# A change to a kernel

A Trainium2 kernel in raw Bass. Each change is traced through the code before it is run; then its result is given, and at the end why.

## The inputs

From the reference program:

~~~python
kernel_name = 'mk_adj_resnorm_d2_adj_r2_0a8c50'
~~~

The reference program's inputs, by name, type and shape:

~~~text
x: float32 [8, 1024, 512]
adj: float32 [8, 1024, 1024]
L0_gnn_mean_relation: float32 [4]
L0_gnn_precision_relation: float32 [4]
L0_gnn_W: float32 [4, 128, 512]
L1_gnn_router_w: float32 [512, 4]
L1_gnn_router_b: float32 [4]
L1_gnn_expert_w: float32 [4, 512, 512]
L1_gnn_bn_gamma: float32 [4, 512]
L1_gnn_bn_beta: float32 [4, 512]
~~~

## The kernel

This version passes the check below. Parts that the changes do not touch are left out, as marked.

~~~python
from contextlib import ExitStack
import concourse.bass as bass
from concourse import mybir
ALU = mybir.AluOpType
ACT = mybir.ActivationFunctionType
F32 = mybir.dt.float32
F16 = mybir.dt.float16
I32 = mybir.dt.int32
AX_X = mybir.AxisListType.X
P = 128
LN_EPS = 1e-5
BN_EPS = 1e-5
SUM_SCALE = 2.0 ** 60
X_SCALE = 2.0 ** 4
W0_SCALE = 2.0 ** 8
ADJ_SCALE = 2.0 ** 10
X1_SCALE = 2.0 ** 8
OUT_EPS = LN_EPS * X1_SCALE ** 2
Z_SCALE = 2.0
W_SCALE = 2.0 ** 8
SOLO = 2
OTHERS = (0, 1, 3)
COLUMN = {0: 0, 1: 1, 3: 2, 2: 3}
ADJ_RING = 3
X_RING = 10
RING = 6
Z_LAG = 9
O_LAG = 13
def wait(eng, sem, value):
    if value > 0:
        eng.wait_ge(sem, value)
def gnn_program(nc, x, adj, mean_rel, prec_rel, w0, router_w, router_b, expert_w, gamma, beta, x1_spill,
                out_spill, w_planes, out):
    NB, NR, D = x.shape
    NK = mean_rel.shape[0]
    E = expert_w.shape[0]
    T = NR // P
    C = D // P
    G = 4
    HALF = NR // 2
    TILES = NB * T
    KW = D // NK
    LAST = TILES + O_LAG + 2
    KEPT = TILES - O_LAG - 1
    assert KEPT == TILES - 2 * T + 2
    assert T == 8 and C == 4 and NK == 4 and HALF == 512 and KW == P and E == 4
    with ExitStack() as ctx:
        def sb(name, shape, dt=F32):
            return ctx.enter_context(nc.sbuf_tensor(name, shape, dt))
        def sem(name):
            return ctx.enter_context(nc.semaphore(name))
        def sems(name, n):
            return [sem(f"{name}{i}") for i in range(n)]
        adj_in = sb("adj_in", [P, ADJ_RING, NR])
        x_in = sb("x_in", [P, X_RING, D])
        adjT = sb("adjT", [P, 2, 2, T, NR], F16)
        x1p = sb("x1p", [P, 2, 2, T, D], F16)
        w_sel = sb("w_sel", [P, 2, C, D], F16)
        w0T = sb("w0T", [P, 2, C, D], F16)
        x_turn = sb("x_turn", [P, 2, 2, 2, C, P], F16)
        adj_cut = sb("adj_cut", [P, 2, 2, NR], F16)
        wgt = sb("wgt", [P, 2, NK - 1, NR])
        zT = sb("zT", [P, 2, 2, C, HALF], F16)
        o_stage = sb("o_stage", [P, 2, HALF])
        ident = sb("ident", [P, P])
        ones = sb("ones", [1, P])
        ones_h = sb("ones_h", [P, 2], F16)
        neg_mu = sb("neg_mu", [P, NK])
        two_var = sb("two_var", [P, NK])
        root = sb("root", [P, NK])
        spread_of = sb("spread_of", [P, NK])
        eps = sb("eps", [P, 3])
        minus_half = sb("minus_half", [P, T])
# ... lines 74 to 103 left out
        ps_t = ctx.enter_context(nc.psum_tensor("ps_t", [P, 2, 512], F32))
        ps_z = ctx.enter_context(nc.psum_tensor("ps_z", [P, 2, 512], F32))
        ps_h = ctx.enter_context(nc.psum_tensor("ps_h", [P, 2, 512], F32))
        ps_o = ctx.enter_context(nc.psum_tensor("ps_o", [P, 512], F32))
        ps_s = ctx.enter_context(nc.psum_tensor("ps_s", [P, 512], F32))
# ... lines 109 to 115 left out
        gauss_landed, router_landed, bn_landed = sem("gauss_landed"), sem("router_landed"), sem("bn_landed")
        pe_h, pe_z, pe_o = (sem(f"pe_{k}") for k in ("h", "z", "o"))
        pe_mean, pe_score, pe_w0, pe_hot, pe_back = (sem(f"pe_{k}") for k in ("mean", "score", "w0", "hot", "back"))
        act_sq, act_w, act_solo = (sem(f"act_{k}") for k in ("sq", "w", "solo"))
# ... lines 120 to 126 left out
            sem(f"dve_{k}") for k in ("tot", "ws", "rest", "y", "stat", "mv"))
        dve_z, dve_ostat, dve_omv, dve_sumT = (sem(f"dve_{k}") for k in ("z", "ostat", "omv", "sumT"))
        dve_routing, dve_route = sem("dve_routing"), sem("dve_route")
        pool_alpha, pool_gauss = sem("pool_alpha"), sem("pool_gauss")
        dve_w0, dve_wlo, dve_bn = sem("dve_w0"), sem("dve_wlo"), sem("dve_bn")
        dve_y2, dve_stat2, dve_mv2 = (sem(f"dve_{k}") for k in ("y2", "stat2", "mv2"))
        act_whi, pool_const, pool_nmr = sem("act_whi"), sem("pool_const"), sem("pool_nmr")
        pool_half, pool_var, pool_rstd = sem("pool_half"), sem("pool_var"), sem("pool_rstd")
        pool_as, pool_ah, pool_al = (sem(f"pool_{k}") for k in ("as", "ah", "al"))
        pool_xs, pool_xh, pool_xl = (sem(f"pool_{k}") for k in ("xs", "xh", "xl"))
        pool_neg, pool_x1, pool_1h, pool_1l = (sem(f"pool_{k}") for k in ("neg", "x1", "1h", "1l"))
        o_back, x1_back, y_stored = (sems(name, RING) for name in ("o_back", "x1_back", "y_stored"))
        xT, x_cut = x_turn[:, 0], x_turn[:, 1]
        def flat(tensor, names):
            return tensor.rearrange(f"p {names} -> p ({names})")
        PART = T * D // 2
        wgt_flat = flat(wgt[:], "a k n")
        adjT_flat = flat(adjT[:], "a h t n").bitcast(F32)
        x1p_flat = flat(x1p[:], "a h t n").bitcast(F32)
        zT_flat = flat(zT[:], "a h c n").bitcast(F32)
        def part(whole, i, at=0):
            return whole[:, at + i * PART:at + (i + 1) * PART]
        def parts(whole, i):
            return [part(whole, i), part(whole, i + 1)]
        r_mv = adj_in[:, 2, 0:8 * T].rearrange("p (i t s) -> p i t s", i=4, s=2)
        r_neg, r_std, r_nmr, r_lnv = (adj_in[:, 2, k * 4 * T:(k + 1) * 4 * T].rearrange("p (i t) -> p i t", i=4) for k in (2, 3, 4, 5))
        FIRST_KEPT = (TILES - T) % X_RING
        assert FIRST_KEPT + G == X_RING
        o_areas = [parts(wgt_flat, 1),
                   [part(wgt_flat, 0), flat(adj_cut[:], "a h n").bitcast(F32)],
                   [flat(x_turn[:], "s a h c n").bitcast(F32), flat(w0T[:], "a c n").bitcast(F32)],
                   parts(adjT_flat, 2),
                   parts(adjT_flat, 4),
                   [part(x1p_flat, 3), flat(w_sel[:], "a c n").bitcast(F32)]]
        y_areas = [None,
                   parts(adjT_flat, 0),
                   parts(x1p_flat, 0),
                   [part(flat(adj_in[:], "a n"), 0), part(x1p_flat, 2)],
                   parts(adjT_flat, 6),
                   parts(zT_flat, 0)]
        o_buf = [[h.rearrange("p (a c n) -> p a c n", a=2, c=C // 2) for h in o] for o in o_areas]
        y_buf = [[x_in[:, FIRST_KEPT:X_RING, :], x_in[:, 0:G, :]]] + [
            [h.rearrange("p (t n) -> p t n", t=G) for h in y] for y in y_areas[1:] + o_areas[2:4]]
        bn_a = o_stage[:, 1, 0:2 * NB * C * E]
        def o_chunk(i, k):
            return o_buf[i][k // 2][:, :, k % 2, :]
        def o_part(i, k, half, columns=slice(0, HALF)):
            return o_buf[i][k // 2][:, half, k % 2, columns]
        def o_rows(n, k, t):
            half, at = t // G, t % G
            return o_part(n % RING, k, half, slice(at * P, (at + 1) * P) if n == 0 else slice(at, HALF, G))
        def rows_of(x, n):
            return x.rearrange("b (g t p) n -> b g p t n" if n == 0 else "b (g p t) n -> b g p t n", g=2, p=P)[batch_of(n)]
        o_lines = out_spill.rearrange("b w r -> b (w r)").rearrange("b (h p a c n) -> b h p a c n", h=2, p=P, a=2, c=C // 2)
        def y_row(i, t):
            return y_buf[i][t // G][:, t % G, :]
        early_in = flat(adjT[:, 1], "h t n").bitcast(F32).rearrange("p (e n) -> p e n", e=E)
        late_in = flat(w_sel[:], "a c n").bitcast(F32)
        plane_buf = [flat(x1p[:, 1], "h t n").rearrange("p (e a n) -> p e a n", e=2, a=2),
                     flat(zT[:], "a h c n").rearrange("p (e a n) -> p e a n", e=2, a=2)]
        def planes(e):
            return plane_buf[e // 2][:, e % 2]
        def expert_in(e):
            return early_in[:, e, :] if e < E - 1 else late_in
        def expert_half(i):
            return i // 2, slice(i % 2 * C * D // 2, (i % 2 + 1) * C * D // 2)
        w0_banks = [ps_z[:, 0, :], ps_z[:, 1, :], ps_o[:], ps_s[:]]
        w0_in = wgt_flat[:, 3 * NR:3 * NR + NK * D].rearrange("p (k d) -> p k d", k=NK)
        ps_y = [ps_t[:, 0, :], ps_t[:, 1, :], ps_h[:, 0, :], ps_h[:, 1, :]]
        def batch_of(n):
            return NB - 1 - n if n < 2 else n - 2
        def landed(sems_, n):
            return sems_[n % RING], n // RING * 32 + (32 if n % RING else 0)
        END_ROWS = NB * T - G
        def even_rows(j):
            return (j + 1) // 2 if j <= END_ROWS else END_ROWS // 2 + j - END_ROWS
        def is_even(j):
            return j % 2 == 0 or j >= END_ROWS
        BY_POOL = (2, 5)
        DVE_COLS, ACT_COLS = slice(0, 2 * P), slice(2 * P, HALF)
        def affine_done(n):
            if n in BY_POOL:
                return pool_affine, C * (BY_POOL.index(n) + 2)
            return act_affine, C * (n + 1 - sum(m < n for m in BY_POOL))
        def landed_o(n):
            return o_back[n % RING], 32 if n < RING else 64 + (32 if n % RING else 0)
        def std_group(n, half):
            return n + 1 + (half if n == 0 else 1) + (half if n == NB - 1 else 0)
        def second_bank(u):
            return u > KEPT + 2 and u % 2 == 1
        FLUSH = TILES - T + Z_LAG
        def z_unit(n):
            if n <= Z_LAG + 2:
                return ((), (0,), (1, 2))[n - Z_LAG] if n >= Z_LAG else ()
            return range(n - Z_LAG, min(TILES, n - Z_LAG + 1))
        def o_units(n):
            u = n - O_LAG
            if n == FLUSH:
                return range(u, TILES - T)
            if FLUSH < n < TILES - T + O_LAG:
                return range(0)
            return range(max(0, u), min(TILES, u + 1))
        def z_ahead_of_o(n):
            return z_taken_first(n) or (n - O_LAG) % T == 0
        def z_taken_first(n):
            return n in (FLUSH - 1, TILES - 1 + Z_LAG)
        def ps_out(u):
            return ps_t[:, 0, :] if second_bank(u) else ps_o[:]
        def out_unit(u):
            half, k = u % T // G, u % G
            if u >= KEPT:
                return o_part(0 if u // T == NB - 1 else 1, k, half)
            return o_stage[:, k % 2, :]
        BN_VAR, BN_DONE, BN_ALL = 16, 21, 23
        block = ctx.enter_context(nc.Block())
        @block.sync
        def _(sp):
# ... lines 244 to 246 left out
            def load_adj(m):
                wait(sp, act_solo, m - ADJ_RING + 1)
                sp.dma_start(adj_in[:, m % ADJ_RING, :], adj_tiles[m]).then_inc(adj_landed[m % ADJ_RING], 16)
            def load_x(m):
                if m >= X_RING:
                    pair = (m - X_RING) // 2
                    sp.wait_ge(x1_stored[pair % 5], 16 * (pair // 5 + 1))
                    sp.wait_ge(pool_1l, m - X_RING + 1)
                sp.dma_start(x_in[:, m % X_RING, :], x_tiles[m]).then_inc(x_landed[m % X_RING], 16)
            def turn_adj(m):
                b, t = m // T, m % T
                if m == T:
                    sp.wait_ge(dve_wlo, 2 * (E - 1))
                if t == 0:
                    wait(sp, pe_z, (b - 2) * T + G)
                if t == G:
                    wait(sp, pe_z, (b - 2) * T + T)
                sp.wait_ge(pool_al, m + 1)
                sp.dma_start_transpose(adjT[:, b % 2, :, :, t * P:(t + 1) * P].rearrange("p h t n -> p (h t) n"),
                                       flat(adj_cut[:, m % 2], "h n")).then_inc(adj_turned[m % 2], 16)
            def turn_x(m):
                wait(sp, pe_h, m - 1)
                sp.wait_ge(pool_xl, m + 1)
                sp.dma_start_transpose(xT[:, m % 2].rearrange("p h c n -> p (h c) n"),
                                       flat(x_cut[:, m % 2], "h c n")).then_inc(x_turned[m % 2], 16)
            def load_expert(e):
                sp.dma_start(expert_in(e).rearrange("p (c k) -> p c k", c=C),
                             expert_w.rearrange("e (c p) k -> e p c k", p=P)[e]).then_inc(experts_landed[e], 16)
            def fetch_o(n):
                i, b = n % RING, batch_of(n)
                if n == 1:
                    sp.wait_ge(dve_ws, NK * (TILES - 1))
                    for k in range(2):
                        sp.wait_ge(o_stored[k], KEPT // 2 * 16)
                        sp.dma_start(o_part(i, k, 0), o_lines[b, 0, :, 0, k, :]).then_inc(o_back[i], 16)
                elif 1 < n < NB:
                    if n == 2:
                        sp.wait_ge(pe_h, TILES)
                    elif n == 3:
                        sp.wait_ge(pe_z, TILES - T)
                    elif n == 4:
                        sp.wait_ge(pe_z, TILES)
                    elif n == 5:
                        sp.wait_ge(pe_o, TILES)
                    for k in range(2):
                        sp.wait_ge(o_stored[k], (b + 1) * T * 8)
                    if n >= RING:
                        for half in range(2):
                            sp.wait_ge(pe_back, (n - RING) * T + (half + 1) * G)
                            for h in range(2):
                                sp.dma_start(o_buf[i][h][:, half], o_lines[b, h, :, half]).then_inc(o_back[i], 16)
                        return
                    for h in range(2):
                        sp.dma_start(o_buf[i][h], o_lines[b, h]).then_inc(o_back[i], 16)
            def store_y(n):
                for g in range(2):
                    dst = rows_of(out, n)[g]
                    if n == NB - 1 and g == 1:
                        sp.wait_ge(dve_out, G // 2)
                        sp.dma_start(dst[:, 0:G // 2], y_buf[n][g][:, 0:G // 2]).then_inc(y_stored[n % RING], 16)
                        sp.wait_ge(act_out, G + G // 2)
                        sp.dma_start(dst[:, G // 2:G], y_buf[n][g][:, G // 2:G]).then_inc(y_stored[n % RING], 16)
                        continue
                    if n == NB - 2 and g == 1:
                        sp.wait_ge(act_out, G)
                    else:
                        sp.wait_ge(pool_out, n * T + (g + 1) * G - (G if n == NB - 1 else 0))
                    sp.dma_start(dst, y_buf[n][g]).then_inc(y_stored[n % RING], 16)
            def fetch_x1(n):
                i, b = n % RING, batch_of(n)
                if n >= RING:
                    sp.wait_ge(pe_back, (n - RING + 3) * T)
                elif n == 5:
                    sp.wait_ge(pe_o, TILES)
                elif n == 3:
                    sp.wait_ge(act_solo, TILES)
                elif n in (1, 2):
                    sp.wait_ge(pe_z, TILES - T)
                for pair in range(b * G, (b + 1) * G):
                    sp.wait_ge(x1_stored[pair % 5], 16 * (pair // 5 + 1))
                for g in range(2):
                    if n == 3 and g == 1:
                        sp.wait_ge(pe_z, TILES)
                    src = rows_of(x1_spill, n)[g]
                    sp.dma_start(y_buf[n][g], src).then_inc(x1_back[i], 16)
            sp.dma_start(two_var[:], prec_rel.rearrange("(o k) -> o k", o=1).broadcast_to([P, NK])).then_inc(gauss_landed, 16)
            load_adj(0)
            load_x(0)
            sp.dma_start(w0_in, w0.rearrange("n o d -> o n d")).then_inc(w0_landed, 16)
            load_adj(1)
            load_x(1)
            load_x(2)
            load_expert(0)
            turn_adj(0)
            turn_x(0)
            sp.dma_start(rw[:], router_w.rearrange("(c p) e -> p c e", p=P)).then_inc(router_landed, 16)
            sp.dma_start(rb[:], router_b.rearrange("(o e) -> o e", o=1)).then_inc(router_landed, 16)
            turn_x(1)
            for n in range(LAST):
                b, u = n // T, n - O_LAG
                if n % 2 == 0 and 0 <= n - 4 < TILES - T:
                    pair = (n - 4) // 2
                    sp.wait_ge(pool_x1, 2 * pair + 2)
                    at = 2 * pair % X_RING
                    sp.dma_start(x1_pairs[pair], x_in[:, at:at + 2, :]).then_inc(x1_stored[pair % 5], 16)
                if n + 2 < TILES:
                    load_adj(n + 2)
                if n + 3 < TILES:
                    load_x(n + 3)
                if u % T == 0 and 0 <= u < TILES:
                    m = u // T
                    if m == NB - 1:
                        for i in range(1, 3):
                            fetch_o(i)
                            fetch_x1(i)
                        fetch_o(3)
                    sp.wait_ge(dve_route, m + 1)
                    wait(sp, pe_o, u)
                    if u == 0:
                        sp.wait_ge(planes_stored, 16 * E)
                    e = sp.value_load(sc_int[0:1, m % 2:m % 2 + 1], min_val=0, max_val=E - 1)
                    sp.dma_start(w_sel[:], w_planes[e]).then_inc(w_landed, 16)
                if n in (3, 5, 7, 9):
                    e = (n - 3) // 2
                    sp.wait_ge(dve_wlo, 2 * e + 2)
                    sp.dma_start(w_planes[e].rearrange("p a c k -> p a (c k)"), planes(e)).then_inc(planes_stored, 16)
                if n + 1 < TILES:
                    turn_adj(n + 1)
                if 0 <= u - 1 < KEPT:
                    half, k = (u - 1) % T // G, (u - 1) % G
                    sp.wait_ge(act_o, u)
                    dst = o_lines[(u - 1) // T, k // 2, :, half, k % 2, :]
                    sp.dma_start(dst, o_stage[:, k % 2, :]).then_inc(o_stored[k % 2], 16)
                if n + 2 < TILES:
                    turn_x(n + 2)
                if n in (0, 2, 4):
                    load_expert(n // 2 + 1)
                if n == 7:
                    with nc.allow_non_contiguous_dma("two small transposed tables"):
                        for k in range(C):
                            sp.dma_start(gamT[:, :, k], gamma[:, k * P:(k + 1) * P].rearrange("e p -> p e")).then_inc(bn_landed, 16)
                            sp.dma_start(betT[:, :, k], beta[:, k * P:(k + 1) * P].rearrange("e p -> p e")).then_inc(bn_landed, 16)
            fetch_x1(3)
            for n in range(4, RING):
                fetch_o(n)
                fetch_x1(n)
            fetch_o(6)
            store_y(0)
            fetch_o(7)
            store_y(1)
            fetch_x1(6)
            store_y(2)
            fetch_x1(7)
            for n in range(3, NB):
                store_y(n)
            for i in range(RING):
                sp.wait_ge(y_stored[i], len(range(i, NB, RING)) * 32 + (16 if i == (NB - 1) % RING else 0))
        @block.gpsimd
        def _(pool):
            g = nc.gpsimd
            def cut_adj(m):
                tile, cut = adj_in[:, m % ADJ_RING, :], adj_cut[:, m % 2]
                pool.wait_ge(adj_landed[m % ADJ_RING], 16 * (m // ADJ_RING + 1))
                if m == 0:
                    pool.wait_ge(dve_as, 1)
                else:
                    g.tensor_scalar(tile, tile, ADJ_SCALE, 1.0, ALU.mult, ALU.mult).then_inc(pool_as, 1)
                    pool.wait_ge(pool_as, m)
                wait(pool, adj_turned[m % 2], 16 * (m // 2))
                g.tensor_scalar(cut[:, 0, :], tile, 1.0, 1.0, ALU.mult, ALU.mult).then_inc(pool_ah, 1)
                pool.wait_ge(pool_ah, m + 1)
                g.tensor_tensor(cut[:, 1, :], tile, cut[:, 0, :], ALU.subtract).then_inc(pool_al, 1)
            def cut_x(m):
                tile, cut = x_in[:, m % X_RING, :], x_cut[:, m % 2].rearrange("p h c n -> p h (c n)")
                pool.wait_ge(x_landed[m % X_RING], 16 * (m // X_RING + 1))
                g.tensor_scalar(tile, tile, X_SCALE, 1.0, ALU.mult, ALU.mult).then_inc(pool_xs, 1)
                pool.wait_ge(pool_xs, m + 1)
                wait(pool, x_turned[m % 2], 16 * (m // 2))
                g.tensor_scalar(cut[:, 0, :], tile, 1.0, 1.0, ALU.mult, ALU.mult).then_inc(pool_xh, 1)
                pool.wait_ge(pool_xh, m + 1)
                g.tensor_tensor(cut[:, 1, :], tile, cut[:, 0, :], ALU.subtract).then_inc(pool_xl, 1)
            def norm_pair(p):
# ... lines 429 to 437 left out
                for m in (2 * p, 2 * p + 1):
# ... lines 439 to 443 left out
                    if t == 0:
                        wait(pool, pe_z, (b - 1) * T)
                        if b == 1:
                            pool.wait_ge(planes_stored, 16 * E)
# ... lines 448 to 470 left out
            for n in range(TILES + 4):
                if n + 1 < TILES:
                    cut_adj(n + 1)
                if n + 2 < TILES:
                    cut_x(n + 2)
                if n % 2 == 1 and 0 <= n - 3 < TILES:
                    norm_pair((n - 3) // 2)
            smalls = [0]
            def minus_mean(n, first, last):
                at, even, odd = n % 4, slice(first, last, 2), slice(first + 1, last, 2)
                pool.wait_ge(dve_mv2, even_rows(n * T + last))
                g.tensor_scalar(r_neg[:, at, even], r_mv[:, at, even, 0], -1.0, 1.0, ALU.mult, ALU.mult).then_inc(pool_small, 1)
                pool.wait_ge(dve_y2, n * T + last)
                g.tensor_scalar(r_neg[:, at, odd], r_mv[:, at, odd, 0], -1.0 / D, 1.0, ALU.mult, ALU.mult).then_inc(pool_small, 1)
                smalls[0] += 2
                pool.wait_ge(pool_small, smalls[0])
            def minus_mean_over_std(n, first, last):
                at, rows = n % 4, slice(first, last)
                g.tensor_tensor(r_nmr[:, at, rows], r_neg[:, at, rows], r_std[:, at, rows], ALU.mult).then_inc(pool_nmr, 1)
            def norm_rows(n, rows):
                for t in rows:
                    row = y_row(n, t)
                    g.tensor_scalar(row, row, r_neg[:, n % 4, t:t + 1], r_std[:, n % 4, t:t + 1],
                                    ALU.add, ALU.mult).then_inc(pool_out, 1)
            def affine(n):
                i, b = n % RING, batch_of(n)
                for k in range(C):
                    block = o_part(i, k, 1) if n == 0 else o_chunk(i, k)
                    g.tensor_scalar(block, block, b_sb[:, b, k:k + 1],
                                    b_sb[:, b, C + k:C + k + 1], ALU.mult, ALU.add).then_inc(pool_affine, 1)
# ... lines 501 to 525 left out
        def _(act):
# ... lines 527 to 530 left out
            def load_spread(k):
                act.reg_load(spread[k], spread_of[0:1, k:k + 1].bitcast(I32))
            def square(n, k, to):
                s.activation(to, adj_in[:, n % ADJ_RING, :], ACT.Square, bias=neg_mu[:, k:k + 1],
                             scale=spread[k]).then_inc(act_sq, 1)
            def weigh_others(n):
                act.wait_ge(act_sq, NK * n + NK - 1)
                w = flat(wgt[:, n % 2], "k n")
                s.activation(w, w, ACT.Exp, scale=-1.0).then_inc(act_w, 1)
            def weigh_solo(n):
                act.wait_ge(act_sq, NK * n + NK)
                wait(act, dve_ws, NK * n - 1)
                s.activation(tot, adj_in[:, n % ADJ_RING, :], ACT.Exp, scale=-1.0).then_inc(act_solo, 1)
            def sum_reciprocal(m):
                act.wait_ge(dve_tot, 3 * m + 3)
                s.activation(tot, tot, ACT.Ln, scale=SUM_SCALE).then_inc(act_ln, 1)
                act.wait_ge(act_ln, m + 1)
                s.activation(tot, tot, ACT.Exp, scale=-1.0).then_inc(act_rec, 1)
            def take_z(n):
                for u in z_unit(n):
                    half, k = u % T // G, u % G
                    act.wait_ge(pe_z, u + 1)
                    if k == 0:
                        wait(act, pe_o, u - G)
                    if u == 0:
                        act.wait_ge(planes_stored, 16 * E)
                    s.activation(zT[:, 0, half, k, :], ps_z[:, u % 2, :], ACT.Copy,
                                 scale=Z_SCALE / (ADJ_SCALE * X1_SCALE)).then_inc(act_z, 1)
            def take_o(n):
                for u in o_units(n):
                    k = u % G
                    act.wait_ge(pe_o, u + 1)
                    if u >= KEPT:
                        act.wait_ge(dve_ws, NK * (TILES if u // T == NB - 1 else TILES - 1))
                        for j in range(2):
                            act.wait_ge(adj_turned[j], 16 * TILES // 2)
                    else:
                        wait(act, o_stored[k % 2], u // 2 * 16)
                        wait(act, dve_ostat, u - 1)
                    if u == TILES - 1:
                        act.wait_ge(dve_ostat, TILES)
                    s.activation(out_unit(u), ps_out(u), ACT.Copy).then_inc(act_o, 1)
            for n in range(LAST):
                if n < TILES:
                    wait(act, pool_as, n)
                    wait(act, dve_ws, NK * (n - 1))
                    if n == 1:
                        act.wait_ge(pe_w0, C)
                    if n == 0:
                        act.wait_ge(dve_as, 1)
                        act.wait_ge(pool_gauss, 2)
                    for j, k in enumerate(OTHERS):
                        if n == 0:
                            load_spread(k)
                        square(n, k, wgt[:, n % 2, j, :])
                if 1 <= n <= 2 * E:
                    e, part_ = expert_half(n - 1)
                    act.wait_ge(experts_landed[e], 16)
                    s.activation(planes(e)[:, 0, part_], expert_in(e)[:, part_], ACT.Copy, scale=W_SCALE).then_inc(act_whi, 1)
                if z_taken_first(n - 1):
                    take_z(n - 1)
                take_o(n - 1)
                if not z_taken_first(n - 1):
                    take_z(n - 1)
                if 0 <= n - 1 < TILES:
                    sum_reciprocal(n - 1)
                if n < TILES:
                    weigh_others(n)
                    act.wait_ge(pool_al, n + 1)
                    if n == 0:
                        load_spread(SOLO)
                    square(n, SOLO, adj_in[:, n % ADJ_RING, :])
                    weigh_solo(n)
                if n == 0:
                    for c in range(C):
                        act.wait_ge(pe_w0, c + 1)
                        s.activation(w0T[:, 0, c, :], w0_banks[c], ACT.Copy, scale=W0_SCALE).then_inc(act_w0, 1)
            act.wait_ge(dve_bn, BN_VAR)
            s.activation(e_lnv[:], e_sq[:], ACT.Ln, bias=eps_bn).then_inc(act_bn, 1)
            act.wait_ge(act_bn, 1)
            s.activation(e_sb[:, :, 0:C], e_lnv[:], ACT.Exp, scale=-0.5).then_inc(act_bn, 1)
            act.wait_ge(dve_bn, BN_DONE)
            def affine(n, chunks):
                i, b = n % RING, batch_of(n)
                if n == 1:
                    act.wait_ge(dve_bn, BN_ALL)
                if n < 2:
                    act.wait_ge(act_o, TILES)
                if n > 0:
                    act.wait_ge(*landed_o(n))
                for k in chunks:
                    block = o_part(i, k, 0, ACT_COLS) if n == 0 else o_chunk(i, k)
                    s.activation(block, block, ACT.Identity,
                                 bias=b_sb[:, b, C + k:C + k + 1], scale=b_sb[:, b, k:k + 1]).then_inc(act_affine, 1)
            def odd_squares(n, h):
                for t in (h * G + 1, h * G + 3):
                    k = n * G + t // 2
                    act.wait_ge(dve_y2, n * T + t + 1)
                    wait(act, act_ssq, k - 1)
                    s.activation(ps_z[:, k % 2, :], y_row(n, t), ACT.Square, bias=r_mv[:, n % 4, t, 0:1],
                                 scale=-float(D), accum_out=r_mv[:, n % 4, t, 1:2]).then_inc(act_ssq, 1)
            def norm(n, rows):
                for t in rows:
                    row = y_row(n, t)
                    s.activation(row, row, ACT.Identity, bias=r_nmr[:, n % 4, t:t + 1],
                                 scale=r_std[:, n % 4, t:t + 1]).then_inc(act_out, 1)
            lns = [0]
            def inverse_std(n, first, last):
                at = n % 4
                groups = [(slice(first, last), 1.0)]
                if n * T + last <= END_ROWS:
                    groups = [(slice(first, last, 2), 1.0), (slice(first + 1, last, 2), float(D) ** -3)]
                    act.wait_ge(act_ssq, n * G + last // 2)
                act.wait_ge(dve_mv2, even_rows(n * T + last))
                for rows, scale in groups:
                    s.activation(r_lnv[:, at, rows], r_mv[:, at, rows, 1], ACT.Ln, bias=eps_out, scale=scale).then_inc(act_lnv, 1)
                lns[0] += len(groups)
                act.wait_ge(act_lnv, lns[0])
                s.activation(r_std[:, at, first:last], r_lnv[:, at, first:last], ACT.Exp, scale=-0.5).then_inc(act_std, 1)
# ... lines 650 to 653 left out
            for n in range(2, NB + 1):
                ahead = n + 1 < NB and n + 1 not in BY_POOL
                if ahead:
                    affine(n + 1, (0, 1))
# ... lines 658 to 670 left out
        def _(dve):
# ... lines 672 to 678 left out
            def split_w0():
                for c in range(C):
                    dve.wait_ge(act_w0, c + 1)
                    v.scalar_tensor_tensor(out=w0T[:, 1, c, :], in0=w0_banks[c], scalar=W0_SCALE, in1=w0T[:, 0, c, :],
                                           op0=ALU.mult, op1=ALU.subtract).then_inc(dve_w0, 1)
                dve.wait_ge(router_landed, 32)
                dve.wait_ge(pool_const, 3)
                v.tensor_scalar(iota_f[:], iota_i[:], 1.0 / E, None, ALU.mult).then_inc(dve_w0, 1)
                dve.wait_ge(dve_w0, C)
                v.tensor_scalar(sc_place, iota_i[:], 1.0 / E, None, ALU.mult).then_inc(dve_w0, 1)
            done = [0]
            def then(ins):
                done[0] += 1
                ins.then_inc(dve_bn, 1)
                dve.wait_ge(dve_bn, done[0])
            def expert_shares():
                dve.wait_ge(pe_hot, 1)
                then(v.tensor_copy(hot[:], ps_s[:, 64:64 + NB * E].rearrange("p (b e) -> p b e", b=NB)))
                then(v.tensor_reduce(e_cnt[:], hot[:].rearrange("p b e -> p e b"), AX_X, ALU.add))
                then(v.tensor_scalar(e_cnt[:], e_cnt[:], 1.0 / NR, None, ALU.max))
                then(v.reciprocal(e_cnt[:], e_cnt[:]))
                for b in range(NB):
                    last = v.tensor_tensor(hot_part[:, b, :], hot[:, b, :], e_cnt[:], ALU.mult)
                then(last)
                dve.wait_ge(bn_landed, 16 * 2 * C)
                v.tensor_scalar(betT[:], betT[:], X1_SCALE, None, ALU.mult)
                then(v.tensor_scalar(gamT[:], gamT[:], X1_SCALE, None, ALU.mult))
# ... lines 706 to 720 left out
            def route(n, k):
# ... lines 722 to 724 left out
                if k == 0:
                    dve.wait_ge(pe_score, b + 1)
                    step = v.scalar_tensor_tensor(out=sc, in0=ps_s[0:1, 8:8 + E], scalar=1.0 / (NR * X1_SCALE),
                                                  in1=rb[:], op0=ALU.mult, op1=ALU.add)
                else:
# ... lines 730 to 743 left out
            def low_z(u):
                dve.wait_ge(act_z, u + 1)
                half, k = u % T // G, u % G
                v.scalar_tensor_tensor(out=zT[:, 1, half, k, :], in0=ps_z[:, u % 2, :],
                                       scalar=Z_SCALE / (ADJ_SCALE * X1_SCALE), in1=zT[:, 0, half, k, :],
                                       op0=ALU.mult, op1=ALU.subtract).then_inc(dve_z, 1)
            def y_stats(m):
                dve.wait_ge(dve_y, m + 1)
                v.bn_stats(y_stat[:, m % 2, :], x_in[:, m % X_RING, :]).then_inc(dve_stat, 1)
            def y_mean_var(m):
                dve.wait_ge(dve_stat, m + 1)
                wait(dve, pool_x1, m // 2 * 2 - 2)
                v.memset(pad, 0.0)
                v.bn_aggr(y_mv[:, m // 2 % 2, m % 2, :], y_stat[:, m % 2, :]).then_inc(dve_mv, 1)
            def o_stats(u):
                b, half, k = u // T, u % T // G, u % G
                if u == TILES - 1:
                    dve.wait_ge(pe_o, u + 1)
                else:
                    dve.wait_ge(act_o, u + 1)
                v.bn_stats(o_stat[:, b % 2, k, half, :], ps_out(u) if u == TILES - 1 else out_unit(u)).then_inc(dve_ostat, 1)
                chunks = range(C) if k == 3 else ()
                if b == NB - 1:
                    chunks = (k,)
                if half == 1 and chunks:
                    dve.wait_ge(dve_ostat, u + 1)
                    v.memset(pad, 0.0)
# ... lines 771 to 774 left out
            def row_sums(m):
# ... lines 776 to 783 left out
                dve.wait_ge(dve_rest, m + 1)
                v.tensor_scalar(wsum[:, m % 2, NK - 1:NK], rest[:], -1.0, NR / W0_SCALE,
                                ALU.mult, ALU.add).then_inc(dve_ws, 1)
                route(m + 1, 3)
# ... lines 788 to 799 left out
                                                  in1=row[:, f], op0=ALU.mult, op1=ALU.add)
                    if k == 1:
                        route(m + 1, 4)
                if kernels[-1] == NK - 1:
                    last.then_inc(dve_y, 1)
            def sum_of_two(n, j):
                if n not in range(TILES):
                    return
                if j == 0:
                    dve.wait_ge(act_w, n + 1)
                    dve.wait_ge(act_solo, n + 1)
                wait(dve, dve_tot, 3 * n + j if j else 0)
                v.tensor_tensor(tot, tot, wgt[:, n % 2, j, :], ALU.add).then_inc(dve_tot, 1)
            for n in range(LAST):
                if 0 <= n - 2 < TILES:
                    y_stats(n - 2)
                if n != FLUSH:
                    for u in z_unit(n - 1):
                        low_z(u)
                if 0 <= n - 2 < TILES:
                    y_mean_var(n - 2)
                for u in o_units(n - 1):
                    o_stats(u)
                if 1 <= n <= 2 * E:
                    e, part_ = expert_half(n - 1)
                    dve.wait_ge(act_whi, n)
                    v.scalar_tensor_tensor(out=planes(e)[:, 1, part_], in0=expert_in(e)[:, part_], scalar=W_SCALE,
                                           in1=planes(e)[:, 0, part_], op0=ALU.mult, op1=ALU.subtract).then_inc(dve_wlo, 1)
                if n % T == 3 and 0 < n // T <= NB:
                    b = n // T - 1
                    dve.wait_ge(pe_mean, b + 1)
                    v.tensor_copy(sumT[:], ps_s[:, 0:C]).then_inc(dve_sumT, 1)
                    dve.wait_ge(dve_sumT, 2 * b + 1)
                    v.tensor_tensor(sumT[:], sumT[:], ps_s[:, C:2 * C], ALU.add).then_inc(dve_sumT, 1)
                if 0 <= n - 1 < TILES:
                    row_sums(n - 1)
                    if n == FLUSH - 1:
                        for u in z_unit(n):
                            low_z(u)
                else:
# ... lines 840 to 856 left out
            then(v.tensor_tensor(newest[:, :, 1], newest[:, :, 1], bn_a[:, 0:C], ALU.add))
            then(v.tensor_tensor(e_sum[:], flat(newest, "c s").rearrange("p (o k) -> p o k", o=1).broadcast_to([P, E, 2 * C]),
                                 hot_part[:, NB - 1, :].rearrange("p (e o) -> p e o", o=1).broadcast_to([P, E, 2 * C]),
                                 ALU.mult))
# ... lines 861 to 871 left out
            def batch_shares(first, last):
                count = last - first
                prod = bn_a[:, 0:count * 2 * C * E].rearrange("p (b k e) -> p b k e", k=2 * C, e=E)
                of_expert = e_sb[:].rearrange("p e k -> p k e").rearrange("p (o k) e -> p o k e", o=1)
                of_batch = hot[:, first:last, :].rearrange("p b (o e) -> p b o e", o=1)
                then(v.tensor_tensor(prod, of_expert.broadcast_to([P, count, 2 * C, E]),
                                     of_batch.broadcast_to([P, count, 2 * C, E]), ALU.mult))
                then(v.tensor_reduce(b_sb[:, first:last, :], prod, AX_X, ALU.add))
# ... lines 880 to 888 left out
            def tail_stats(j):
                d = even_rows(j)
                dve.wait_ge(dve_y2, j + 1)
                wait(dve, dve_mv2, d - 1)
                v.bn_stats(y_stat[:, d % 2, :], y_row(j // T, j % T)).then_inc(dve_stat2, 1)
            def tail_mean_var(j):
                d = even_rows(j)
                dve.wait_ge(dve_stat2, d + 1)
                if j == NB * T - 1:
                    dve.wait_ge(dve_mv2, d)
                v.memset(pad, 0.0)
                v.bn_aggr(r_mv[:, j // T % 4, j % T, :], y_stat[:, d % 2, :]).then_inc(dve_mv2, 1)
            dve.wait_ge(pool_1l, TILES)
            dve.wait_ge(dve_mv, TILES)
            for j in range(NB * T + 2):
                if j < NB * T:
                    n, t = j // T, j % T
                    if t == 0:
                        wait(dve, *landed(x1_back, n))
                    row = y_row(n, t)
                    if t == 0:
                        wait(dve, pool_out, (n - 3) * T)
                    dve.wait_ge(pe_back, j + 1)
                    if is_even(j):
                        v.scalar_tensor_tensor(out=row, in0=ps_y[t % 4], scalar=0.0, in1=row, op0=ALU.max,
                                               op1=ALU.add).then_inc(dve_y2, 1)
                    else:
                        v.scalar_tensor_tensor(out=row, in0=ps_y[t % 4], scalar=0.0, in1=row, op0=ALU.max, op1=ALU.add,
                                               accum_out=r_mv[:, n % 4, t, 0:1]).then_inc(dve_y2, 1)
                if 0 <= j - 1 < NB * T and is_even(j - 1):
                    tail_stats(j - 1)
                if 0 <= j - 2 and is_even(j - 2):
                    tail_mean_var(j - 2)
            late = slice(G + G // 2, T)
# ... lines 923 to 929 left out
        def _(pe):
            te = nc.tensor
            PRODUCTS = ((0, 0), (0, 1), (1, 0))
# ... lines 933 to 938 left out
            pe.wait_ge(dve_w0, C + 2)
            def mean(b, half):
                for c in range(C):
                    for t in range(half * G, (half + 1) * G):
                        for side in range(2):
                            at = half * C + c
                            last = te.matmul(ps_s[:, at:at + 1], x1p[:, b % 2, side, t, c * P:(c + 1) * P], ones_h[:, 0:1],
                                             start=(t % G + side == 0), stop=(t % G == G - 1 and side == 1))
                return last
            def h_product(n):
                pe.wait_ge(x_turned[n % 2], 16 * (n // 2 + 1))
                wait(pe, dve_y, n - 1)
                for c in range(C):
                    for i, (left, right) in enumerate(PRODUCTS):
                        last = te.matmul(ps_h[:, n % 2, :], xT[:, n % 2, left, c, :], w0T[:, right, c, :],
                                         start=(c + i == 0), stop=(c == C - 1 and i == 2))
                last.then_inc(pe_h, 1)
            def z_product(u):
                b, half, k = u // T, u % T // G, u % G
                if k == 0:
                    for j in range(2):
                        pe.wait_ge(adj_turned[j], 16 * (u + G) // 2)
                wait(pe, dve_z, u - 1)
                for t in range(T):
                    if u % T == 0:
                        pe.wait_ge(pool_1l, u + t + 1)
                    for i, (left, right) in enumerate(PRODUCTS):
                        last = te.matmul(ps_z[:, u % 2, :], x1p[:, b % 2, left, t, k * P:(k + 1) * P],
                                         adjT[:, b % 2, right, t, half * HALF:(half + 1) * HALF],
                                         start=(t + i == 0), stop=(t == T - 1 and i == 2))
                last.then_inc(pe_z, 1)
                if u % T == 0:
                    mean(b, 1).then_inc(pe_mean, 1)
            def o_product(u):
                half, k = u % T // G, u % G
                if u % T == 0:
                    pe.wait_ge(w_landed, 16 * (u // T + 1))
                if k == 0:
                    pe.wait_ge(dve_z, u + G)
                if second_bank(u):
                    pe.wait_ge(dve_ws, NK * TILES)
                wait(pe, act_o, u - 1 if u > KEPT + 2 else u)
                for c in range(C):
                    for i, (left, right) in enumerate(PRODUCTS):
                        last = te.matmul(ps_out(u), w_sel[:, left, c, k * P:(k + 1) * P], zT[:, right, half, c, :],
                                         start=(c + i == 0), stop=(c == C - 1 and i == 2))
                last.then_inc(pe_o, 1)
            for n in range(LAST):
                if n % T == 4 and 0 < n // T <= NB:
                    b = n // T - 1
                    pe.wait_ge(dve_sumT, 2 * b + 2)
# ... lines 990 to 999 left out
                if z_ahead_of_o(n):
                    for u in z_unit(n):
                        z_product(u)
                for u in o_units(n):
                    o_product(u)
                if not z_ahead_of_o(n):
                    for u in z_unit(n):
                        z_product(u)
                if n % T == 6 and 0 <= n - 6 < TILES:
                    b = n // T
                    pe.wait_ge(pool_1l, b * T + G)
                    wait(pe, dve_route, b)
                    mean(b, 0)
            for n in range(NB):
                for t in range(T):
                    if n == 0 and t == 0:
                        pe.wait_ge(dve_affine, C)
                    if n == 0 and t == 2:
                        pe.wait_ge(act_affine, C)
                    if n == 0 and t == G:
                        pe.wait_ge(pool_affine, C)
                    if n > 0 and t == 0:
                        pe.wait_ge(*affine_done(n))
                    wait(pe, dve_y2, n * T + t - 3)
                    for c in range(C):
                        last = te.transpose(ps_y[t % 4][:, c * P:(c + 1) * P], o_rows(n, c, t),
                                            ident[:])
                    last.then_inc(pe_back, 1)
_INS = ['x', 'adj', 'L0_gnn_mean_relation', 'L0_gnn_precision_relation', 'L0_gnn_W', 'L1_gnn_router_w',
        'L1_gnn_router_b', 'L1_gnn_expert_w', 'L1_gnn_bn_gamma', 'L1_gnn_bn_beta']
def kernel(**inputs):
# ... lines 1031 to 1036 left out
    for name in _INS:
        a = _np.ascontiguousarray(inputs[name])
        arrays[f"in_{name}_dram"] = a
        args.append(nc.dram_tensor(f"in_{name}_dram", a.shape, _mybir.dt.from_np(a.dtype), kind="ExternalInput").ap())
    nb, rows, width = inputs['x'].shape
    x1_spill = nc.dram_tensor("x1_spill", (nb, rows, width), F32, kind="Internal").ap()
    out_spill = nc.dram_tensor("out_spill", (nb, width, rows), F32, kind="Internal").ap()
    out = nc.dram_tensor("out_0_dram", (nb, rows, width), F32, kind="ExternalOutput").ap()
    experts, _, wide = inputs['L1_gnn_expert_w'].shape
    w_planes = nc.dram_tensor("w_planes", (experts, 128, 2, width // 128, wide), _mybir.dt.float16, kind="Internal").ap()
# ... lines 1047 to 1050 left out
~~~

## The check

Each version is built for the chip and then run in the instruction-level simulator with its race detector on. The run must end, and the outputs must be finite and agree with the reference within bounds. A version can fail by a data race, a semaphore race, a deadlock, NaN or inf, wrong values, a read of memory that it has not written, or a refusal by the build. The simulator fills memory that was never written with NaN and refuses most reads of bytes that still belong to an earlier tile. The race detector takes semaphore waits and drains, with what follows from them, as order. Queue order serves between TensorE's matmuls and transposes, except in the row-tile case below; on another engine it does not order a compute instruction's write after an earlier compute instruction's read, whatever the distance. It also counts as data races, when nothing orders them, two engines on one PSUM bank and 32-partition quadrant, reads included; two matmuls from different row tiles of one tiling mode into one bank and quadrant; and two Pool instructions in which different Q7 cores both read or both write the same 16 partitions, the cores being counted from each operand's start partition. A wait on an engine's compute instruction covers its earlier compute instructions. Most reads of SBUF or PSUM bytes last written under another tensor's name are refused, padding included.

## Change 1, to the kernel above

~~~diff
--- before.py
+++ after.py
@@ -53,7 +53,7 @@
             return [sem(f"{name}{i}") for i in range(n)]
         adj_in = sb("adj_in", [P, ADJ_RING, NR])
         x_in = sb("x_in", [P, X_RING, D])
-        adjT = sb("adjT", [P, 2, 2, T, NR], F16)
+        adjT = sb("adjT", [P, 2, 2, 2, T, HALF], F16)
         x1p = sb("x1p", [P, 2, 2, T, D], F16)
         w_sel = sb("w_sel", [P, 2, C, D], F16)
         w0T = sb("w0T", [P, 2, C, D], F16)
@@ -141,7 +141,7 @@
             return tensor.rearrange(f"p {names} -> p ({names})")
         PART = T * D // 2
         wgt_flat = flat(wgt[:], "a k n")
-        adjT_flat = flat(adjT[:], "a h t n").bitcast(F32)
+        adjT_flat = flat(adjT[:], "a g h t n").bitcast(F32)
         x1p_flat = flat(x1p[:], "a h t n").bitcast(F32)
         zT_flat = flat(zT[:], "a h c n").bitcast(F32)
         def part(whole, i, at=0):
@@ -180,7 +180,7 @@
         o_lines = out_spill.rearrange("b w r -> b (w r)").rearrange("b (h p a c n) -> b h p a c n", h=2, p=P, a=2, c=C // 2)
         def y_row(i, t):
             return y_buf[i][t // G][:, t % G, :]
-        early_in = flat(adjT[:, 1], "h t n").bitcast(F32).rearrange("p (e n) -> p e n", e=E)
+        early_in = flat(adjT[:, 1], "g h t n").bitcast(F32).rearrange("p (e n) -> p e n", e=E)
         late_in = flat(w_sel[:], "a c n").bitcast(F32)
         plane_buf = [flat(x1p[:, 1], "h t n").rearrange("p (e a n) -> p e a n", e=2, a=2),
                      flat(zT[:], "a h c n").rearrange("p (e a n) -> p e a n", e=2, a=2)]
@@ -219,6 +219,8 @@
             if n <= Z_LAG + 2:
                 return ((), (0,), (1, 2))[n - Z_LAG] if n >= Z_LAG else ()
             return range(n - Z_LAG, min(TILES, n - Z_LAG + 1))
+        def z_halves(n):
+            return z_unit(n)[:1], z_unit(n)[1:]
         def o_units(n):
             u = n - O_LAG
             if n == FLUSH:
@@ -262,7 +264,7 @@
                 if t == G:
                     wait(sp, pe_z, (b - 2) * T + T)
                 sp.wait_ge(pool_al, m + 1)
-                sp.dma_start_transpose(adjT[:, b % 2, :, :, t * P:(t + 1) * P].rearrange("p h t n -> p (h t) n"),
+                sp.dma_start_transpose(adjT[:, b % 2, t // G, :, :, t % G * P:(t % G + 1) * P].rearrange("p h t n -> p (h t) n"),
                                        flat(adj_cut[:, m % 2], "h n")).then_inc(adj_turned[m % 2], 16)
             def turn_x(m):
                 wait(sp, pe_h, m - 1)
@@ -285,7 +287,7 @@
                     elif n == 3:
                         sp.wait_ge(pe_z, TILES - T)
                     elif n == 4:
-                        sp.wait_ge(pe_z, TILES)
+                        sp.wait_ge(pe_z, TILES - G)
                     elif n == 5:
                         sp.wait_ge(pe_o, TILES)
                     for k in range(2):
@@ -326,6 +328,7 @@
                     sp.wait_ge(x1_stored[pair % 5], 16 * (pair // 5 + 1))
                 for g in range(2):
                     if n == 3 and g == 1:
+                        fetch_o(4)
                         sp.wait_ge(pe_z, TILES)
                     src = rows_of(x1_spill, n)[g]
                     sp.dma_start(y_buf[n][g], src).then_inc(x1_back[i], 16)
@@ -353,16 +356,16 @@
                     load_adj(n + 2)
                 if n + 3 < TILES:
                     load_x(n + 3)
-                if u % T == 0 and 0 <= u < TILES:
-                    m = u // T
+                if (u + 1) % T == 0 and 0 <= u + 1 < TILES:
+                    m = (u + 1) // T
                     if m == NB - 1:
                         for i in range(1, 3):
                             fetch_o(i)
                             fetch_x1(i)
                         fetch_o(3)
                     sp.wait_ge(dve_route, m + 1)
-                    wait(sp, pe_o, u)
-                    if u == 0:
+                    wait(sp, pe_o, u + 1)
+                    if m == 0:
                         sp.wait_ge(planes_stored, 16 * E)
                     e = sp.value_load(sc_int[0:1, m % 2:m % 2 + 1], min_val=0, max_val=E - 1)
                     sp.dma_start(w_sel[:], w_planes[e]).then_inc(w_landed, 16)
@@ -546,8 +549,8 @@
                 s.activation(tot, tot, ACT.Ln, scale=SUM_SCALE).then_inc(act_ln, 1)
                 act.wait_ge(act_ln, m + 1)
                 s.activation(tot, tot, ACT.Exp, scale=-1.0).then_inc(act_rec, 1)
-            def take_z(n):
-                for u in z_unit(n):
+            def take_z(units):
+                for u in units:
                     half, k = u % T // G, u % G
                     act.wait_ge(pe_z, u + 1)
                     if k == 0:
@@ -588,14 +591,15 @@
                     act.wait_ge(experts_landed[e], 16)
                     s.activation(planes(e)[:, 0, part_], expert_in(e)[:, part_], ACT.Copy, scale=W_SCALE).then_inc(act_whi, 1)
                 if z_taken_first(n - 1):
-                    take_z(n - 1)
+                    take_z(z_halves(n - 1)[0])
                 take_o(n - 1)
                 if not z_taken_first(n - 1):
-                    take_z(n - 1)
+                    take_z(z_halves(n - 1)[0])
                 if 0 <= n - 1 < TILES:
                     sum_reciprocal(n - 1)
                 if n < TILES:
                     weigh_others(n)
+                    take_z(z_halves(n - 1)[1])
                     act.wait_ge(pool_al, n + 1)
                     if n == 0:
                         load_spread(SOLO)
@@ -814,7 +818,7 @@
                 if 0 <= n - 2 < TILES:
                     y_stats(n - 2)
                 if n != FLUSH:
-                    for u in z_unit(n - 1):
+                    for u in (*z_halves(n - 2)[1], *z_halves(n - 1)[0]):
                         low_z(u)
                 if 0 <= n - 2 < TILES:
                     y_mean_var(n - 2)
@@ -964,7 +968,7 @@
                         pe.wait_ge(pool_1l, u + t + 1)
                     for i, (left, right) in enumerate(PRODUCTS):
                         last = te.matmul(ps_z[:, u % 2, :], x1p[:, b % 2, left, t, k * P:(k + 1) * P],
-                                         adjT[:, b % 2, right, t, half * HALF:(half + 1) * HALF],
+                                         adjT[:, b % 2, half, right, t, :],
                                          start=(t + i == 0), stop=(t == T - 1 and i == 2))
                 last.then_inc(pe_z, 1)
                 if u % T == 0:
~~~

### Trace

1. The hunks in diff order.
 - `adjT` becomes `[P, 2, 2, 2, T, HALF]`, ordered parity, row half, plane, tile, column.
 - `adjT_flat` and `early_in` name the extra axis `g`.
 - `z_halves(n)` is new: the first unit of `z_unit(n)`, and the rest.
 - `turn_adj` writes `adjT[:, b % 2, t // G, :, :, t % G * P:...]`.
 - `fetch_o(4)` waits `pe_z` at `TILES - G` in place of `TILES`.
 - `fetch_x1(3)` calls `fetch_o(4)` before its second half.
 - The `w_sel` load runs one SP iteration earlier, at `(u + 1) % T == 0`.
 - `take_z` takes units; ACT takes the second part after `weigh_others`.
 - DVE runs `low_z` over `(*z_halves(n - 2)[1], *z_halves(n - 1)[0])`.
 - `z_product` reads `adjT[:, b % 2, half, right, t, :]`.

2. Layout of `adjT`. Old size per partition: 2·2·8·1024 fp16. New: 2·2·2·8·512, the same 64 KiB. Row tile t of the adjacency goes to columns `t*P` of the 1024; half t // 4 and column t % 4 · 128 name the same element. For t = 0 that is half 0 column 0, for t = 5 half 1 column 128, for t = 7 half 1 column 384. In the transpose destination, h steps 8·512 and t steps 512, so `(h t)` merges into 16 blocks of 128. The matmul's moving operand is 512 contiguous fp16 of the same plane, tile and half. Values agree.

3. Reuse of `adjT` between batches. `turn_adj` at t = 0 waits `pe_z` at (b−2)·8+4, when units 0..3 (half 0) of batch b−2 are done; at t = 4 it waits for all 8. Half 0 is now a contiguous block, and those waits still cover exactly the block rewritten. `early_in` lies in parity 1, 4·2048 floats = 8192 floats, exactly its size, and `m == T` waits `dve_wlo` 6. This closes.

4. Tail buffers. `PART` is 2048 floats, and one (parity, half) block is 8192 fp16 = 4096 floats = two parts. Parts 0,1 are parity 0 half 0; 2,3 parity 0 half 1; 4,5 parity 1 half 0; 6,7 parity 1 half 1. The constants imply NB = 8 if `fetch_o(7)` is the last fetch, so batch 7 has parity 1 and TILES = 64. `o_areas[4]` is parts 4,5, read last by units 56..59. The wait at 60 suffices for it. `y_areas[4]` is parts 6,7, needing `pe_z` 64; `fetch_x1(4)` has no wait of its own, but SP has already executed `sp.wait_ge(pe_z, TILES)` inside `fetch_x1(3)`. `fetch_o(3)` and `fetch_x1(1)` use parity 0 and wait 56. These are sound.

5. How many times does `fetch_o(4)` run? The new call sits under `if n == 3 and g == 1:`. After the main loop SP executes `fetch_x1(3)`, whose g = 1 trip makes the call. The following printed lines are untouched by any hunk:
 `for n in range(4, RING):` / `fetch_o(n)` / `fetch_x1(n)`
 The trip n = 4 calls `fetch_o(4)` again. Nothing in `fetch_o` remembers a previous call: `elif 1 < n < NB` holds, `n >= RING` does not, and both `sp.dma_start(o_buf[i][h], o_lines[b, h]).then_inc(o_back[i], 16)` are issued again. The four DMAs are h = 0, 1 and again h = 0, 1, and each pair writes the same bytes of `o_buf[4]`.

6. Does anything order the second pair after the first? Between them SP executes `sp.wait_ge(pe_z, TILES)`, the `x1_back[3]` DMA, `pe_z` at 60 and the `o_stored` waits. None is on `o_back[4]`. `pe_z` 64 comes from z products, which wait on `adj_turned`, `dve_z` and `pool_1l`; nothing there hears that the first pair landed. ACT's `affine(4)` does wait `o_back[4]`, but SP waits for nothing ACT does after it before re-issuing. The Trainium skill's page on DMA says two DMAs on one queue are not ordered, and that only the full completion semaphore shows data has landed. Two unordered writes of the same SBUF bytes follow.

7. The consumer. `affine_done` puts n = 4 on ACT; it waits `landed_o(4)` = (`o_back[4]`, 32) and works in place on `o_chunk(4, k)`. The total is now 64, so 32 can be reached while the second pair is still due: that pair may overwrite normalised columns with raw ones, and PE's transposes read there too. The wait at 32 can also be met by a mixture of the four +16 increments, a semaphore fault of the same cause. That wait is on ACT after the batch-norm tables are ready, later than SP issues the second pair.

8. The earlier `w_sel` load. For batch m it now runs at SP n = 8m+12. It waits `pe_o` 8m, so every read of the previous weights is complete; for m = 0, `planes_stored` 64 covers the `late_in` readers, whose planes were stored at n = 9. Could it deadlock? At that point `turn_adj` has been issued through 8m+12, `turn_x` through 8m+13, and stores through unit 8m−3. Unit 8m−1 on PE at n = 8m+12 needs `act_o` 8m−1, and ACT's unit 8m−2 needs stores only through 8m−4. `mean(m, 1)` is at PE n = 8m+9, `dve_sumT` at DVE n = 8m+11. The score and parts of `route` are left out (lines 722 to 743 and 990 to 999), so the iteration in which `dve_route` rises is not fully visible; the visible `route(m + 1, 3)` sits in row sums that need only work already issued.
 For m = 7 at n = 68: `fetch_o(1)` needs 25 stores per slot, all issued by n = 63, and `pe_z` 56 comes at PE n = 64. No cycle shows.

9. The z split. `z_unit(11)` = (1, 2) is the only pair, giving (1,) and (2,). ACT at n = 12 takes 1, then 2 after `weigh_others(12)`. DVE at n = 12 does 1, at n = 13 does 2 then 3. `z_product(3)` at PE n = 12 needs `dve_z` 2, `z_product(4)` at PE n = 13 needs 3; both arrive without waiting on later PE work. Ranges slice to ranges, and empty tuples are harmless. The order 0, 1, 2, 3 of the semaphores is kept.

10. Weighing. Layout, waits, z split and weight load hold on the printed lines. The duplicate call in step 5 is certain: on every schedule two DMA pairs write `o_buf[4]` with no wait on `o_back[4]` between. That race is met at the second issue, ahead of ACT's ambiguous wait on `o_back[4]`; wrong values are only possible on some timings. The forecast is a data race, with the semaphore race as the nearest alternative.

Verdict before the run: it fails with a data race (chance of passing: 4 in 100).

### Result

The version failed with a data race.

~~~text
RaceCondition: Single-core race (core 0)
WRITE(adjT) without proper synchronization with prior op WRITE(adjT) that updates o_back4 to 16, but this WRITE only waited on o_back4 >= 0. Both are SDMA packets (numbered per (queue, engine) ring, over the whole run, in the order their producers registered them): prior is packets on HWDGE queue of SP (qSPDynamicHW) engines 0,1,2,3,4,5,6,7,8,9,10,11,12,13,14,15 (#373 on engine 0); current is packets on HWDGE queue of SP (qSPDynamicHW) engines 0,1,2,3,4,5,6,7,8,9,10,11,12,13,14,15 (#376 on engine 0): same ring (engine 0), but no packet from #373 up to (not including) #376 carries DMB or WB, an [cut]
Prior Instruction I-1026 :  SP DMACopy wait:S[o_stored1]>=192 out=[dt.float32@adjT_set+8192:[[16384, 128], [1, 2048]]] in=[dt.float32@out_spill_set+1048576:[[2048, 128], [1, 2048]]] queue=qSPDynamicHW mode=Copy oob_is_err=True cce_op=AluOpType.bypass single_packet=False ant_dge_precooked=True  update:S[o_back4]+=16
Current Instruction I-1033 :  SP DMACopy wait:S[o_stored1]>=192 out=[dt.float32@adjT_set+8192:[[16384, 128], [1, 2048]]] in=[dt.float32@out_spill_set+1048576:[[2048, 128], [1, 2048]]] queue=qSPDynamicHW mode=Copy oob_is_err=True cce_op=AluOpType.bypass single_packet=False ant_dge_precooked=True  update:S[o_back4]+=16
~~~

## Trying a fix

Step 5 found it: I-1026 and I-1033 are both the h = 0 copy of `fetch_o(4)`, batch 2, into `adjT` part 4 (float 8192), updating `o_back4`. One issue must go; dropping the later one keeps the early fetch. The message is cut after "DMB or WB, an".

~~~diff
--- before.py
+++ after.py
@@ -391,5 +391,6 @@
                             sp.dma_start(betT[:, :, k], beta[:, k * P:(k + 1) * P].rearrange("e p -> p e")).then_inc(bn_landed, 16)
             fetch_x1(3)
-            for n in range(4, RING):
+            fetch_x1(4)
+            for n in range(5, RING):
                 fetch_o(n)
                 fetch_x1(n)
~~~

`fetch_o(4)` now runs once, inside `fetch_x1(3)`, so `o_back[4]` ends at the 32 that `affine(4)` awaits. `fetch_x1(4)` still follows SP's wait for `pe_z` 64, and the early copy needs only half 0, free at 60. The remaining risk is a fault that this race hid, above all in the earlier `w_sel` load, whose routing code is partly left out; the printed waits show no cycle. Chance of passing: 88 in 100.

The patched version passed the check.

The patched version passed, which confirms for the simulator that one issue of `fetch_o(4)` is enough and that no fault was hidden behind the race; it was not run on a chip. The patch cures the fault. It gives up no part of the change: the early fetch at `pe_z` 60 stays. The layout, the z split and the earlier `w_sel` load passed together, none of them tested alone.

## Why change 1 failed

The rule is in the Trainium skill's DMA page: one queue does not order a DMA's write after an earlier DMA's write, and only the full completion semaphore shows that the data has landed. Before the change the loop `for n in range(4, RING):` made the only call for n = 4, so `o_buf[4]` was filled once.

On a chip both pairs carry the same bytes, so harm needs the second pair to land after ACT's in-place `affine(4)` starts. ACT's wait at 32 of 64 permits that, though ACT gets there late (not run).

The trace in hindsight. Steps 5 and 6 decided it.

Step 8 is false in four places. "`turn_adj` has been issued through 8m+12, `turn_x` through 8m+13, and stores through unit 8m−3" fails for m = 7: by n = 68 both turns have ended at tile 63, and the stores at unit 49 (`KEPT` = 50). "Unit 8m−1 on PE at n = 8m+12 needs `act_o` 8m−1" fails for m = 7: unit 55 runs at `FLUSH` = 65 and waits `act_o` 54. "`mean(m, 1)` is at PE n = 8m+9" fails for m = 0, where unit 0 runs at n = 10. "ACT's unit 8m−2 needs stores only through 8m−4" fails for m = 7: unit 54 is past `KEPT`, so `take_o` waits for no store there. In step 4, "`fetch_x1(4)` has no wait of its own" holds only for `pe_z`: it does wait on `x1_stored`. None of them touches the finding.

Step 8 also leaned on left-out parts of `route`. The pass of the patched version settles, for the simulator only, the layout, the earlier weight load and the z split. Step 7's second fault, `o_back[4]` reaching 64 against a wait of 32, is absent there: one pair gives 32.

To carry over. When a DMA-issuing helper is called from a new, earlier place, check whether the old call, including one hidden in a loop range, still runs. If it does, the same buffer is written twice, which is a race unless waits or drains order the second write after the first and order it against the buffer's users, and its semaphore exceeds the count that the consumer waits for.
